# A change to a kernel

A Trainium2 kernel in raw Bass. Each change is traced through the code before it is run; then its result is given, and at the end why.

## The inputs

From the reference program:

~~~python
kernel_name = 'mk_sandwich_d1_jaxref_r4_c83c6a'
~~~

The reference program's inputs, by name, type and shape:

~~~text
L0_attn_x: float32 [1, 4096, 512]
L0_attn_A_log: float32 [512, 16]
L0_attn_D_skip: float32 [512]
L0_attn_W_x: float32 [512, 96]
L0_attn_W_dt: float32 [64, 512]
L0_attn_b_dt: float32 [512]
L0_ffn_gate_w: float32 [512, 8]
L0_ffn_w1: float32 [8, 512, 2048]
L0_ffn_b1: float32 [8, 2048]
L0_ffn_w2: float32 [8, 2048, 512]
L0_ffn_b2: float32 [8, 512]
L0_ffn_wd: float32 [8, 512, 32]
L0_ffn_wu: float32 [8, 32, 512]
L0_ffn_sw1: float32 [512, 2048]
L0_ffn_sb1: float32 [2048]
L0_ffn_sw2: float32 [2048, 512]
L0_ffn_sb2: float32 [512]
L0_ffn_swd: float32 [512, 32]
L0_ffn_swu: float32 [32, 512]
~~~

## The kernel

This version passes the check below. Parts that the changes do not touch are left out, as marked.

~~~python
from contextlib import ExitStack
import concourse.bass as bass
from concourse import mybir
F32 = mybir.dt.float32
F32R = mybir.dt.float32r
I32 = mybir.dt.int32
ALU = mybir.AluOpType
ACT = mybir.ActivationFunctionType
AXX = mybir.AxisListType.X
P = 128
T, D = 4096, 512
NS, RANK = 16, 64
DT = D // P
# ... lines 14 to 16 left out
NT = T // P
E, K = 8, 2
CAP = int(T * 1.25 / E)
SLOTS = K * CAP
FF, LR = 4 * D, 32
FC = FF // P
# ... lines 23 to 31 left out
def pass_gate(eng, sem, value, gate):
    after(eng, sem, value)
    eng.sem_inc(gate, 1)
def prepare(nc, sem, const, early, x, A_log, D_skip, W_x, W_dt, b_dt, dt_d, dtx_d, bc_d, xT_d):
    ident, A_neg, eps, Dg = const["ident"], const["A_neg"], const["eps"], const["Dg"]
    NX = RANK + 2 * NS
    XR = 3
    with ExitStack() as ctx:
        def sb(name, shape, dt=F32):
            return ctx.enter_context(nc.sbuf_tensor(name, shape, dt))
# ... lines 42 to 57 left out
        psT = [ctx.enter_context(nc.psum_tensor(f"a_psT{q}", [P, CH], F32)) for q in range(2)]
        psX = ctx.enter_context(nc.psum_tensor("a_psX", [P, CH], F32))
        psZ = ctx.enter_context(nc.psum_tensor("a_psZ", [P, DT, CH], F32))
# ... lines 61 to 65 left out
        s_st, s_mv, s_sd, s_neg, s_rs, s_nm = (
            sem(f"a_{n}") for n in ("stats", "meanvar", "var_eps", "minus_mean", "rstd", "nmr"))
# ... lines 68 to 290 left out
NU = NS * DT
U_RING, PR_RING = 6, 5
U_LEAD = 5
WIDE = 117
J = FC + 1
BT = 4
# ... lines 297 to 333 left out
def mix(nc, sem, const, early, x, dt_d, dtx_d, bc_d, xT_d, w, ws_d, lgT_d, x1_d, xt_d, sh_d):
# ... lines 335 to 338 left out
    with ExitStack() as ctx:
        def sb(name, shape, dt=F32):
            return ctx.enter_context(nc.sbuf_tensor(name, shape, dt))
# ... lines 342 to 356 left out
        carry, b1T = few[:, 0:NU], few[:, NU:NU + FC]
# ... lines 358 to 363 left out
        psY = ctx.enter_context(nc.psum_tensor("b_psY", [P, CT, P], F32))
        psH = ctx.enter_context(nc.psum_tensor("b_psH", [P, CH], F32))
        psS = [ctx.enter_context(nc.psum_tensor(f"b_psS{t}", [P, D], F32)) for t in range(BT)]
# ... lines 367 to 369 left out
        s_ys, s_st, s_mv, s_sd, s_rs, s_nm, s_yn, s_st2, s_mv1, s_sd2, s_rs2, s_nm2 = (
            sem(f"b_{n}") for n in ("y_out", "stats", "meanvar", "var_eps", "rstd", "nmr", "normed", "stats2",
                                    "meanvar_x1", "var_eps2", "rstd2", "nmr2"))
# ... lines 373 to 377 left out
        s_xn, s_T, s_xhi, s_xlo = (sem(f"b_{n}") for n in ("x_normed", "x_turned", "x_hi", "x_lo"))
# ... lines 379 to 381 left out
        s_mm1, s_ev, s_g, s_h0a, s_h0, s_hh, s_hl, s_mm2, s_yev = (
            sem(f"b_{n}") for n in ("hidden", "hidden_out", "gelu", "low_rank_hi", "low_rank_h", "h_hi", "h_lo", "mm2",
                                    "shared_out"))
# ... lines 385 to 961 left out
SB = T // (BT * P)
ST = SLOTS // P
EB = ((0, 2), (2, 4), (6, 4))
# ... lines 965 to 968 left out
FRONT, FRONT_0 = (2, 6, 10, 14), (15, 16)
BATCH = 8
# ... lines 971 to 978 stand in the diff
WEIGH_AT = (4, 6, 8, 10)
TG2 = 2
PAIRS = NT // TG2
# ... lines 982 to 989 left out
    def sb(name, shape, dt, where):
        return where.enter_context(nc.sbuf_tensor(name, shape, dt))
# ... lines 992 to 998 left out
    return dict(sums_of=sums_of, x1_of=x1_of, W1=(W1h, W1l), W2=(W2h, W2l))
def experts(nc, sem, const, w, ws_d, lgT_d, x1_d, xt_d, acc_d, w_d, out_d):
    ident, eps, mv1 = const["ident"], const["eps"], const["mv_x1"]
    wgt = const["wgt"]
    with ExitStack() as ctx:
        def sb(name, shape, dt=F32, where=ctx):
            return where.enter_context(nc.sbuf_tensor(name, shape, dt))
# ... lines 1006 to 1023 left out
        rt = ExitStack()
        OH = sb("OH", [P, K, NT, E], F32, rt)
        RA = sb("RA", [P, K, NT, E], F32, rt)
        RB = sb("RB", [P, K, NT, E], F32, rt)
        U, ones = sb("U", [P, P], F32, rt), sb("ones", [P, P], F32, rt)
        lg = sb("lg", [P, NT, E], F32, rt)
        m8, r8, w8 = sb("m8", [P, NT], F32, rt), sb("r8", [P, NT], F32, rt), sb("w8", [P, E], F32, rt)
        mx, pos = sb("mx", [P, K, NT], F32, rt), sb("pos", [P, K, NT], F32, rt)
# ... lines 1032 to 1037 stand in the diff
        weight_rows = ones[0:K * NT, :]
        late = RB[:, 1, :, :].rearrange("p t e -> p (t e)").bitcast(I32)
        row_i = late[:, 0:K * NT].rearrange("p (k t) -> p k t", k=K)
# ... lines 1041 to 1048 left out
        late_x.close()
        Xa = (sb("Xah", [P, DT, 512], F32R), sb("Xal", [P, DT, 512], F32R))
# ... lines 1051 to 1057 stand in the diff
        st = tail[:, 0:24].rearrange("p (q t n) -> p q t n", q=2, t=TG2)
        mv = tail[:, 24:40].rearrange("p (q t n) -> p q t n", q=4, t=TG2)
        sd, rs, nm = (tail[:, 40 + 8 * i:48 + 8 * i].rearrange("p (q t) -> p q t", q=4) for i in range(3))
        half = mv1[:, 0, :]
        flat = "p k t e -> p (k t e)"
        fresh = xrow[0][:, :]
        OH_t, RA_t, RB_t = (OH[:, :, :, :].rearrange("p k t e -> p k e t"),
                            RA[:, :, :, :].rearrange(flat).rearrange("p (k e t) -> p k e t", k=K, e=E),
                            RB[:, :, :, :].rearrange(flat).rearrange("p (k e t) -> p k e t", k=K, e=E))
        psH = [ctx.enter_context(nc.psum_tensor(f"c_psH{q}", [P, 512], F32)) for q in range(2)]
        psT = [ctx.enter_context(nc.psum_tensor(f"c_psT{q}", [P, DT, P], F32)) for q in range(2)]
        psY = [ctx.enter_context(nc.psum_tensor(f"c_psY{t}", [P, D], F32)) for t in range(BT)]
# ... lines 1070 to 1073 left out
        s_wg = [sem(f"c_weights_gathered{k}") for k in range(len(EB))]
        s_wT, s_wTc, s_wst, s_b2w = (sem(f"c_{n}") for n in ("weights_turned", "weights_rows", "weights_stored", "b2_weighed"))
        s_spare, s_slots, s_sidx, s_share = (
            sem(f"c_{n}") for n in ("spare_rows", "slot_rows", "scatter_rows", "share"))
        s_whi, s_wlo = sem("c_weights_hi"), sem("c_weights_lo")
        s_bin, s_bt, s_b1, s_b2 = (sem(f"c_{n}") for n in ("b1_in", "b1_turned", "b1", "b2"))
        s_T, s_xhi, s_xlo = (sem(f"c_{n}") for n in ("turned", "x_hi", "x_lo"))
        s_mm1, s_gelu, s_hhi, s_hlo, s_mm2, s_yev = (
            sem(f"c_{n}") for n in ("hidden", "gelu", "h_hi", "h_lo", "mm2", "y_out"))
        s_lin, s_lT, s_lg = (sem(f"c_{n}") for n in ("logits_in", "logits_turned", "logits"))
# ... lines 1084 to 1090 stand in the diff
        d_in, d_out = ([sem(f"d_pair_{n}{q}") for q in range(4)] for n in ("in", "stored"))
        d_rows = [sem(f"d_rows_gathered{m}") for m in range(LASTS)]
# ... lines 1093 to 1114 left out
            return 2 * P + (b % 4 // 2 * 2 + b // 4) * BT * E
        def shared(b):
# ... lines 1117 to 1123 stand in the diff
            r = raw[w_ % RING]
            if w_ < 2:
# ... lines 1126 to 1143 left out
        def weights_of(e):
            def at(a):
                return a[bass.ds(e, 1), :, :].rearrange("o r c -> (o r) c")
            return at(w["w1"]), at(w["w2"]), at(w["wd"]), at(w["wu"])
        def first_piece(s):
            return (s - 1) * PIECES
        def first_round(s):
# ... lines 1151 to 1163 stand in the diff
                after_j = (at_k, j + 1) if j + 1 < J else (at_k + 1, 0)
                if after_j[0] == k:
                    steps.setdefault(after_j[1], []).append(lambda g=g: pair(g))
            for m, j in enumerate(ROW_AT):
                if k == 2:
                    steps.setdefault(j + 1, []).append(lambda m=m: row(m))
            return steps
        @block.sync
        def _(sp):
            def load_chunk(s, wset, j):
                for w_ in pieces_of(j):
                    pass_gate(sp, s_wlo, first_piece(s) + w_ - RING + 1, g_sp)
                    src, view = piece(wset, w_)[:2]
                    if w_ in (2, 3):
                        for g in range(2):
                            sp.dma_start(view[g * LR:(g + 1) * LR, :], src).then_inc(s_raw[w_ % RING], 16)
                        view = view[2 * LR:L3, :]
                    sp.dma_start(view, src).then_inc(s_raw[w_ % RING], 16)
            def load_pieces(s, wset):
                for j in range(J):
                    load_chunk(s, wset, j)
            def bias2(e, at):
                pass_gate(sp, s_b2w, at["t0"], g_sp)
                sp.dma_start(b2bc[:, :], w["b2"][bass.ds(e, 1), :].rearrange("o d -> (o d)").partition_broadcast(P))\
                    .then_inc(s_b2, 16)
            sp.dma_start(raw[0][:, 0:P], w["b1"].rearrange("e (c p) -> (e c) p", p=P)).then_inc(s_bin, 16)
            sp.dma_start(raw[1][0:FC, 0:P], w["sb1"].rearrange("(c p) -> c p", p=P)).then_inc(s_bin, 16)
            for b in range(SB):
# ... lines 1192 to 1202 stand in the diff
                sp.dma_start(pairs[q][0][:, :, :], pair_rows(acc_d, g)).then_inc(d_in[q], 16)
# ... lines 1204 to 1209 left out
            sp.wait_ge(s_mm1, (expert(E - 1, 0)["B"] + 1) * J)
# ... lines 1211 to 1227 left out
        def _(act):
            def convert(s, w_, used=None):
# ... lines 1230 to 1234 left out
                nc.scalar.copy(hi, view).then_inc(s_whi, 1)
            def convert_chunk(s, j, old=None):
                for w_ in pieces_of(j):
                    convert(s, w_, None if old is None else old["B"] * J + j + 1)
            def x_hi(at, xb, used, t):
                act.wait_ge(s_T, at["x0"] + t + 1)
                if used is not None:
                    after(act, s_mm1, used)
                nc.scalar.copy(X[xb][0][:, :, t * P:(t + 1) * P], psT[t % 2][:, :, :]).then_inc(s_xhi, 1)
            def weigh_bias(at, t):
                if at["gathered"]:
# ... lines 1246 to 1252 stand in the diff
                    act.wait_ge(s_share, 1)
# ... lines 1254 to 1260 left out
            def norm_pair(g):
                i, n = unit(g)
                for t in range(n):
                    normed(i, pairs[PAIR_SLOT[g]][0][:, t, :], t, n)
# ... lines 1265 to 1271 stand in the diff
                    after(act, s_hlo, G + j)
                    if j == 0:
                        nc.scalar.activation(h32[0:L3, 0:n * P], psH[0][0:L3, 0:n * P], ACT.Gelu).then_inc(s_gelu, 1)
                    else:
                        nc.scalar.activation(h32[:, 0:n * P], psH[j % 2][:, 0:n * P], ACT.Gelu, bias=b1[:, j - 1:j])
                        after(act, s_mm2, G + j - 1 if j >= 2 else G)
                        nc.scalar.activation(hh[j % 2][:, 0:n * P], psH[j % 2][:, 0:n * P], ACT.Gelu,
                                             bias=b1[:, j - 1:j]).then_inc(s_gelu, 1)
                    if nxt and j - 1 in front and front.index(j - 1) < nxt[0]["n"]:
# ... lines 1281 to 1290 stand in the diff
                if nxt and J - 1 in front:
                    x_hi(*nxt, front.index(J - 1))
            act.wait_ge(s_bt, 1)
            nc.scalar.copy(b1T[:, 0:E * FC], psT[0][:, 0, 0:E * FC]).then_inc(s_b1, 1)
            nc.scalar.copy(b1T[:, E * FC:], psT[0][:, 1, 0:FC]).then_inc(s_b1, 1)
# ... lines 1296 to 1299 left out
            def store_weights():
                act.wait_ge(s_wT, 1)
# ... lines 1302 to 1308 stand in the diff
                for o in range(BATCH):
                    t = i * BATCH % NT + o
                    high = high1[:, i % 2, o, :]
                    last = nc.scalar.mul(high, high.bitcast(F32), tok_f[:, t:t + 1])
                last.then_inc(s_high, 1)
# ... lines 1314 to 1332 stand in the diff
            nc.scalar.activation(sd[:, 0, 1:2], eps, ACT.Sqrt)
# ... lines 1334 to 1339 left out
        def _(pool):
            def gather(e, k, t):
                at = expert(e, k)
                pass_gate(pool, s_T, at["x0"] + t - 1, g_pool)
                nc.gpsimd.indirect_dma_start(
                    out=xrow[t % 2][:, :], out_offset=None, in_=xt_d[:, :],
                    in_offset=bass.IndirectOffsetOnAxis(ap=idx[:, EB[k][0] + t:EB[k][0] + t + 1], axis=0),
                    bounds_check=T - 1).then_inc(s_xg[t % 2], 16)
            def slots_known(e):
                pass_gate(pool, s_idx, e + 1, g_pool)
            def store_shared(b):
                for t in range(BT):
                    pool.wait_ge(s_yev, t + 1)
# ... lines 1353 to 1355 left out
            def gathers(e, k, ts):
                for t in ts:
# ... lines 1358 to 1372 stand in the diff
                for t in range(EB[k][1]):
                    i = Y_TILE[k][t]
                    pass_gate(pool, s_yev, at["t0"] + t + 1, g_pool)
                    nc.gpsimd.indirect_dma_start(
                        out=acc_d[:, :],
                        out_offset=bass.IndirectOffsetOnAxis(ap=sidx[:, EB[k][0] + t:EB[k][0] + t + 1], axis=0),
                        in_=yst[i][:, :], in_offset=None, bounds_check=T + SLOTS - 1,
                        compute_op=ALU.add).then_inc(s_yst[i], 16)
# ... lines 1381 to 1399 left out
            for e in range(E):
                nc.gpsimd.memset(w8[:, e:e + 1], float(E - e)).then_inc(s_rc, 1)
# ... lines 1402 to 1406 left out
            nc.gpsimd.memset(fresh.rearrange("p (x t) -> p x t", t=NT)[:, :, 0:1], 0.0).then_inc(s_rc, 1)
# ... lines 1408 to 1411 left out
            pool.wait_ge(s_wst, K * 16)
            gather_weights(0, 0)
            gathers(0, 1, range(2))
# ... lines 1415 to 1420 stand in the diff
                gathers(e, 2, range(2, 4))
                gather_weights(e, 2)
                slots_known(e + 1)
                gathers(e + 1, 0, range(2))
                gather_weights(e + 1, 0)
                scatter(e, 1)
                gathers(e + 1, 1, range(2))
                scatter(e, 2)
                gathers(e + 1, 1, range(2, 4))
                gather_weights(e + 1, 1)
# ... lines 1431 to 1441 left out
            def gather_last(m):
                col = EB[1][0] + m
                pool.wait_ge(s_mm1, expert(E - 1, 2)["B"] * J + m + 2)
                for out, table in ((sums_of[m], acc_d), (x1_of[m], x1_d)):
                    nc.gpsimd.indirect_dma_start(
                        out=out[:, :], out_offset=None, in_=table[0:T, :],
                        in_offset=bass.IndirectOffsetOnAxis(ap=idx[:, col:col + 1], axis=0),
                        bounds_check=T - 1).then_inc(d_rows[m], 16)
            def scatter_last(m):
                col = EB[1][0] + m
                pool.wait_ge(d_x, tiles_before(PAIRS + m) + 1)
                nc.gpsimd.indirect_dma_start(
                    out=out_d[:, :],
# ... lines 1455 to 1461 stand in the diff
            gathers(E - 1, 2, range(2, 3))
# ... lines 1463 to 1483 left out
        def _(dve):
            def x_lo(at, xb, t):
                dve.wait_ge(s_xhi, at["x0"] + t + 1)
                cols = slice(t * P, (t + 1) * P)
                nc.vector.tensor_tensor(X[xb][1][:, :, cols], psT[t % 2][:, :, :], X[xb][0][:, :, cols].bitcast(F32),
                                        ALU.subtract).then_inc(s_xlo, 1)
            def leave(at, t):
                dve.wait_ge(s_mm2, (at["B"] + 1) * J)
                dve.wait_ge(s_b2w, at["t0"] + t + 1)
                out, scale = y_out(at, t)
                nc.vector.scalar_tensor_tensor(out, psY[t][:, :], scale, out, ALU.mult, ALU.add).then_inc(s_yev, 1)
            def lows(s, j):
                for w_ in pieces_of(j):
                    _, _, hi, lo, view = piece(SHARED_W, w_)
                    if w_ in (2, 3):
# ... lines 1499 to 1505 stand in the diff
                    after(dve, s_mm2, G + j - 1 if j >= 2 else G)
                    dve.wait_ge(s_gelu, G + j + 1)
                    if j == 0:
                        two, third = ((slice(*r), a[1]) for r in ((0, 2 * LR), (2 * LR, L3)))
                        nc.vector.tensor_copy(hh[0][two], h32[two])
                        nc.vector.tensor_copy(hl[0][third], h32[third]).then_inc(s_hhi, 1)
                        dve.wait_ge(s_hhi, at["B"] + 1)
                        nc.vector.tensor_tensor(hh[0][third], h32[third], hl[0][third].bitcast(F32), ALU.subtract)\
                            .then_inc(s_hlo, 1)
                    else:
                        nc.vector.tensor_tensor(hl[j % 2][a], h32[a], hh[j % 2][a].bitcast(F32), ALU.subtract)\
                            .then_inc(s_hlo, 1)
                    if late is not None and j == 0:
                        for t in (2, 3):
                            leave(late, t)
                    if nxt and j - 1 in front and front.index(j - 1) < nxt[0]["n"]:
                        x_lo(*nxt, front.index(j - 1))
# ... lines 1523 to 1532 stand in the diff
                    for t in range(2):
                        leave(at, t)
            count = [0]
            def step(ins):
                count[0] += 1
                ins.then_inc(s_v, 1)
                dve.wait_ge(s_v, count[0])
# ... lines 1540 to 1543 left out
            def less_max():
                dve.wait_ge(s_lg, SB)
# ... lines 1546 to 1553 left out
            def pick(k):
                step(v.tensor_reduce(wgt[:, k, :], lg[:, :, :], AXX, ALU.max))
                step(v.tensor_tensor(RB[:, k, :, :], lg[:, :, :], over_e(wgt[:, k, :]), ALU.is_equal))
                step(v.tensor_tensor(RB[:, k, :, :], RB[:, k, :, :], w8b, ALU.mult))
                step(v.tensor_reduce(mx[:, k, :], RB[:, k, :, :], AXX, ALU.max))
            def mark(k):
                step(v.tensor_tensor(OH[:, k, :, :], RB[:, k, :, :], over_e(mx[:, k, :]), ALU.is_equal))
                if k + 1 < K:
                    step(v.scalar_tensor_tensor(lg[:, :, :], OH[:, k, :, :], -2.0, lg[:, :, :], ALU.mult, ALU.add))
                else:
                    assert count[0] == PICKED
            def totals():
                dve.wait_ge(s_cum, 1)
                dve.wait_ge(s_cf, 2)
                step(v.tensor_copy(RB_t, psT[1][:, :, :].rearrange("p a b -> p (a b)")
                                   .rearrange("p (k t e) -> p k e t", k=K, e=E)))
# ... lines 1570 to 1575 stand in the diff
                step(v.tensor_tensor(RA_t, RA_t, psT[0][:, :, :].rearrange("p a b -> p (a b)")
                                     .rearrange("p (k t e) -> p k e t", k=K, e=E), ALU.add))
                step(v.tensor_tensor(RA_t, RA_t, OH_t, ALU.mult))
                step(v.tensor_reduce(pos[:, :, :], RA_t.rearrange("p k e t -> p k t e"), AXX, ALU.add))
            def table_rows():
                keep, row, far = (RB[:, 0, i * 8:(i + 1) * 8, :].rearrange("p (k a) e -> p k (a e)", k=K)
# ... lines 1582 to 1591 stand in the diff
                step(v.tensor_scalar(hl_i[:, 0, :, :], row_i, P.bit_length() - 1, None,
                                     ALU.logical_shift_right))
# ... lines 1594 to 1607 stand in the diff
                def spread(a, n):
                    return a.unsqueeze(2).to_broadcast([P, BATCH, n])
# ... lines 1610 to 1613 left out
                v.tensor_tensor(high, counts(E * ST), spread(hl_f[:, 0, k, r], E * ST), ALU.is_equal).then_inc(s_heq, 1)
                v.tensor_tensor(low, counts(P), spread(hl_f[:, 1, k, r], P), ALU.is_equal).then_inc(s_low, 1)
            def find_slots():
# ... lines 1617 to 1628 stand in the diff
                dve.wait_ge(s_slots, 3)
            def logits():
                dve.wait_ge(s_lT, 2)
                for b in range(SB):
                    o = logit_column(b)
# ... lines 1634 to 1644 stand in the diff
                for t in range(n):
# ... lines 1646 to 1692 left out
            def steps_of(k):
                steps = step_after(k, add_pair, add_rows)
# ... lines 1695 to 1697 left out
                if k == 2:
                    for m, j in enumerate(ROW_AT):
                        steps.setdefault(j, []).append(lambda m=m: sum_rows(m))
                    for o, j in enumerate(FILL_AT):
# ... lines 1702 to 1714 stand in the diff
            run(expert(e, 2), late=expert(e, 1), extra=steps_of(2), leaves=False)
# ... lines 1716 to 1724 left out
        def _(pe):
            def turn(at, t):
                pe.wait_ge(s_xg[t % 2], (at["x0"] // 2 + t // 2 + 1) * 16)
# ... lines 1728 to 1739 left out
            def run(at, xb, s, lead=None, nxt=None, extra=None, final=False, front=FRONT):
# ... lines 1741 to 1743 left out
                def up(j):
# ... lines 1745 to 1750 left out
                    if j == 0:
                        if at["gathered"]:
                            pe.wait_ge(s_xlo, at["x0"] + n)
# ... lines 1754 to 1759 left out
                def down(j):
# ... lines 1761 to 1763 left out
                    for t in range(n):
# ... lines 1765 to 1771 stand in the diff
                        for i, (a, b) in enumerate(((hh, wh), (hh, wl), (hl, wh))):
                            last = nc.tensor.matmul(psY[t][:, :], a[j % 2][:, c], b,
                                                    start=False, stop=(j == J - 1 and i == 2))
                        if final and j == J - 1 and t < n - 1:
                            last.then_inc(d_done, 1)
                    last.then_inc(d_done if final and j == J - 1 else s_mm2, 1)
# ... lines 1778 to 1818 left out
            def add_slots(i):
                pe.wait_ge(s_low, i + 1)
                pe.wait_ge(s_high, i + 1)
                for o in range(BATCH):
                    last = nc.tensor.matmul(psT[0][:, 0, 0:E * ST], low1[:, i % 2, o, :], high1[:, i % 2, o, :],
                                            start=(i == 0 and o == 0), stop=(i == BATCHES - 1 and o == BATCH - 1))
                last.then_inc(s_add, 1)
            steps = {0: [turn_logits], 3: [cumulate], 6: [turn_weights], FRONT_0[0] - 1: [lambda: pe.wait_ge(s_wTc, 1)]}
            for i, j in enumerate(BATCH_AT):
# ... lines 1828 to 1836 stand in the diff
_INS = dict(x="L0_attn_x", A_log="L0_attn_A_log", D_skip="L0_attn_D_skip", W_x="L0_attn_W_x", W_dt="L0_attn_W_dt",
            b_dt="L0_attn_b_dt", gate="L0_ffn_gate_w", w1="L0_ffn_w1", b1="L0_ffn_b1", w2="L0_ffn_w2", b2="L0_ffn_b2",
            wd="L0_ffn_wd", wu="L0_ffn_wu", sw1="L0_ffn_sw1", sb1="L0_ffn_sb1", sw2="L0_ffn_sw2", sb2="L0_ffn_sb2",
            swd="L0_ffn_swd", swu="L0_ffn_swu")
def program(nc, a, out):
    with ExitStack() as ctx:
        def sem(name):
            return ctx.enter_context(nc.semaphore(name))
        def dram(name, shape, dt=F32):
            return nc.dram_tensor(name, shape, dt).ap()
        dt_d, dtx_d = dram("dt_d", (DT, P, T)), dram("dtx_d", (DT, P, T))
# ... lines 1848 to 1854 stand in the diff
        const["wgt"] = ctx.enter_context(nc.sbuf_tensor("wgt", [P, K, NT], F32))
# ... lines 1856 to 1889 left out
            const["slots"] = kept_tile("slot_rows", [P, 2, E * ST], F32)
# ... lines 1891 to 1911 left out
~~~

## The check

Each version is built for the chip and then run in the instruction-level simulator with its race detector on. The run must end, and the outputs must be finite and agree with the reference within bounds. A version can fail by a data race, a semaphore race, a deadlock, NaN or inf, wrong values, a read of memory that it has not written, or a refusal by the build. The simulator fills memory that was never written with NaN and refuses most reads of bytes that still belong to an earlier tile.

## Change 1, to the kernel above

~~~diff
--- before.py
+++ after.py
@@ -971,8 +971,8 @@
 BATCHES = K * NT // BATCH
 BATCH_AT = (6, 7, 8, 9, 10, 11, 12, 12)
 PICKED = 4 + 6 * K
-TRAIL = 2
-REST_AT = (1, 3)
+TRAIL, LATE_TRAIL = 2, 6
+LEAN = 3
 Y_TILE = ((0, 1), (2, 3, 0, 1), (2, 3, 0, 1))
 Y_TURN = ((0, 0), (0, 0, 1, 1), (1, 1, 2, 2))
 Y_USES = (3, 3, 2, 2)
@@ -1032,6 +1032,10 @@
         tok, tok_f = sb("tok", [P, NT], I32, rt), sb("tok_f", [P, NT], F32, rt)
         spare = sb("spare", [P, E * ST], F32, rt)
         count_f = sb("count_f", [P, P], F32, rt)
+        kept_of, base_of = sb("kept_of", [P, K, E], F32, rt), sb("base_of", [P, K, E], F32, rt)
+        held, lean, place, first_of = (sb(n, [P, E], F32, rt) for n in ("held", "lean", "place", "first_of"))
+        lone = sb("lone", [P, 4], F32, rt)
+        expert_at = sb("expert_at", [P, E], I32, rt)
         low1 = sb("low_one_hot", [P, 2, BATCH, P], F32R, rt)
         high1 = sb("high_one_hot", [P, 2, BATCH, E * ST], F32R, rt)
         count_i = RA[:, :, :, :].rearrange("p k t e -> p (k t e)").bitcast(I32)[:, 0:P]
@@ -1051,7 +1055,7 @@
         X = (Xa, Xb, (sb("Xch", [P, DT, 256], F32R), sb("Xcl", [P, DT, 256], F32R)))
         biases, slots, few = const["biases"], const["slots"], const["lists"]
         b1T, b1e = biases[:, 0:(E + 1) * FC], biases[:, (E + 1) * FC:(E + 2) * FC]
-        slot_g, slot_s = slots[:, 0, :], slots[:, 1, :]
+        slot_w, slot_s = slots[:, 0, :], slots[:, 1, :]
         idx, sidx = few[:, 0:ST].bitcast(I32), few[:, ST:2 * ST].bitcast(I32)
         wsl = few[:, 2 * ST:3 * ST]
         tail = wgt[:, :, :].rearrange("p k t -> p (k t)")
@@ -1084,7 +1088,7 @@
         s_rc, s_v, s_ex, s_cum, s_rows, s_low, s_high, s_add, s_idx = (
             sem(f"c_{n}") for n in ("router_consts", "router_step", "router_exp", "cumulated",
                                     "rows", "low_one_hot", "high_one_hot", "slots_added", "expert_slots"))
-        s_heq = sem("c_high_equal")
+        s_heq, s_order = sem("c_high_equal"), sem("c_expert_order")
         s_cf, s_st = sem("c_counts"), sem("c_slot_tokens")
         s_b1e = sem("c_b1_expert")
         g_sp, g_pool, g_pe, g_act, g_dve = (sem(f"c_gate_{n}") for n in ("sp", "pool", "pe", "act", "dve"))
@@ -1117,7 +1121,22 @@
             return dict(B=0, t0=0, n=BT, gathered=False, k=2)
         def expert(e, k):
             o, n = EB[k]
-            return dict(B=e * 3 + 1 + k, t0=e * ST + BT + o, x0=e * ST + o, n=n, gathered=True, e=e, k=k)
+            less = int(e >= LEAN)
+            return dict(B=e * 3 + 1 + k - less, t0=e * ST + BT + o - 2 * less, x0=e * ST + o - 2 * less, n=n, gathered=True,
+                        e=e, k=k, before=2 if k == 1 and e != LEAN else 4)
+        def first_k(e):
+            return 1 if e == LEAN else 0
+        def first(e):
+            return expert(e, first_k(e))
+        def slot_columns(e, k):
+            o, n = EB[k]
+            o += e * ST - (EB[0][1] if e == LEAN else 0)
+            return range(o, o + n)
+        def weights_in(e, k):
+            return (e + 1 - (k == 0 and e >= LEAN)) * EB[k][1] * 16
+        def rest_of(e):
+            n = TRAIL if e else LATE_TRAIL
+            return {1 + (2 * i if e else i): J - n + i for i in range(n)}
         X_OF = (2, 0, 1)
         def piece(wset, w_):
             W1, W2, WD, WU = wset
@@ -1151,13 +1170,13 @@
             return (s - 1) * (PIECES // RING)
         SHARED_W = (w["sw1"], w["sw2"], w["swd"], w["swu"])
         def added(e, i):
-            return (1 + e * Y_USES[i]) * 16
+            return (1 + e * Y_USES[i] - (e > LEAN and i < 2)) * 16
         def y_out(at, t):
             k = at["k"]
             return yst[Y_TILE[k][t]][:, :], wsl[:, EB[k][0] + t:EB[k][0] + t + 1]
         def y_free(e, k, t):
             i = Y_TILE[k][t]
-            return i, (1 + e * Y_USES[i] + Y_TURN[k][t]) * 16
+            return i, (1 + e * Y_USES[i] + Y_TURN[k][t] - (e >= LEAN and i < 2)) * 16
         def step_after(k, pair, row):
             steps = {}
             for g, (at_k, j) in enumerate(PAIR_AT):
@@ -1192,11 +1211,11 @@
                 sp.dma_start(logits_in(b), lgT_d[:, b * BT * P:(b + 1) * BT * P]).then_inc(s_lin, 16)
             sp.dma_start(b2bc[:, :], w["sb2"].partition_broadcast(P)).then_inc(s_b2, 16)
             sp.wait_ge(s_bt, 1)
-            load_pieces(1, weights_of(0))
-            bias2(0, expert(0, 0))
-            for e in range(1, E):
-                load_pieces(e + 1, weights_of(e))
-                bias2(e, expert(e, 0))
+            sp.wait_ge(s_order, 1)
+            of = [sp.value_load(expert_at[0:1, e:e + 1], min_val=0, max_val=E - 1) for e in range(E)]
+            for e in range(E):
+                load_pieces(e + 1, weights_of(of[e]))
+                bias2(of[e], first(e))
             def load_pair(g):
                 q, n = pair_use(g)
                 after(sp, d_out[q], n * 16)
@@ -1246,7 +1265,7 @@
                     e, k = at["e"], at["k"]
                     i, free = y_free(e, k, t)
                     pass_gate(act, s_b2, (e + 2) * 16, g_act)
-                    pass_gate(act, s_wg[k], (e + 1) * EB[k][1] * 16, g_act)
+                    pass_gate(act, s_wg[k], weights_in(e, k), g_act)
                     pass_gate(act, s_yst[i], free, g_act)
                 else:
                     act.wait_ge(s_b2, 16)
@@ -1265,7 +1284,7 @@
             def norm_rows(m):
                 i, n = unit(m=m)
                 normed(i, last_y(m)[:, :], 0, n)
-            def run(at, b1, nxt=None, wset=None, rest=None, extra=None, weigh=True, front=FRONT):
+            def run(at, b1, nxt=None, wset=None, rest=None, extra=None, weigh=True, front=FRONT, trail=TRAIL):
                 G, n = at["B"] * J, at["n"]
                 for j in range(J):
                     act.wait_ge(s_mm1, G + j + 1)
@@ -1281,10 +1300,10 @@
                         x_hi(*nxt, front.index(j - 1))
                     if weigh and j in WEIGH_AT and WEIGH_AT.index(j) < n:
                         weigh_bias(at, WEIGH_AT.index(j))
-                    if wset is not None and j >= TRAIL:
-                        convert_chunk(wset, j - TRAIL, at)
-                    if rest is not None and j in REST_AT:
-                        convert_chunk(rest[0], J - TRAIL + REST_AT.index(j), rest[1])
+                    if wset is not None and j >= trail:
+                        convert_chunk(wset, j - trail, at)
+                    if rest is not None and j in rest_of(rest[0] - 1):
+                        convert_chunk(rest[0], rest_of(rest[0] - 1)[j], rest[1])
                     if extra and j in extra:
                         for part in extra[j]:
                             part()
@@ -1302,7 +1321,8 @@
                 nc.scalar.copy(weight_rows, psT[1][0:K * NT, 0, :]).then_inc(s_wTc, 1)
                 act.wait_ge(s_wTc, 1)
                 for k in range(K):
-                    act.dma_start(w_d[k].rearrange("(r p) o -> r (p o)", p=P), weight_rows[k * NT:(k + 1) * NT, :])\
+                    act.dma_start(w_d[k * T:(k + 1) * T, :].rearrange("(r p) o -> r (p o)", p=P),
+                                  weight_rows[k * NT:(k + 1) * NT, :])\
                         .then_inc(s_wst, 16)
             def weigh_one_hots(i):
                 act.wait_ge(s_heq, i + 1)
@@ -1314,19 +1334,26 @@
             steps = {1: [exponentials], 7: [store_weights]}
             for i, j in enumerate(BATCH_AT):
                 steps.setdefault(j, []).append(lambda i=i: weigh_one_hots(i))
-            run(shared(SB - 1), b1T[:, E * FC:], nxt=(expert(0, 0), X_OF[0], None), front=FRONT_0, wset=1, extra=steps)
+            run(shared(SB - 1), b1T[:, E * FC:], nxt=(expert(0, 0), X_OF[0], None), front=FRONT_0, wset=1, extra=steps,
+                trail=LATE_TRAIL)
+            act.wait_ge(s_order, 1)
+            of = [act.value_load(expert_at[0:1, e:e + 1], min_val=0, max_val=E - 1) for e in range(E)]
             def expert_blocks(e, last=False):
                 def nxt(e_, k):
-                    return (expert(e_, k), X_OF[k], (expert(e_, k)["B"] - 2) * J + 1)
-                pass_gate(act, s_gelu, expert(e, 0)["B"] * J, g_act)
-                nc.scalar.copy(b1e[:, :], b1T[:, bass.ds(e * FC, FC)]).then_inc(s_b1e, 1)
+                    return (expert(e_, k), X_OF[k], (expert(e_, k)["B"] - (1 if e_ == LEAN else 2)) * J + 1)
+                rest = (e + 1, expert(e - 1, 2) if e else shared(SB - 1))
+                pass_gate(act, s_gelu, first(e)["B"] * J, g_act)
+                nc.scalar.copy(b1e[:, :], b1T[:, bass.ds(of[e] * FC, FC)]).then_inc(s_b1e, 1)
                 act.wait_ge(s_b1e, e + 1)
-                run(expert(e, 0), b1e, nxt=nxt(e, 1), rest=(e + 1, expert(e - 1, 2) if e else shared(SB - 1)))
-                run(expert(e, 1), b1e, nxt=nxt(e, 2), extra=step_after(1, norm_pair, norm_rows) if last else None)
+                if e == LEAN:
+                    run(expert(e, 1), b1e, nxt=nxt(e, 2), rest=rest)
+                else:
+                    run(expert(e, 0), b1e, nxt=nxt(e, 1), rest=rest)
+                    run(expert(e, 1), b1e, nxt=nxt(e, 2), extra=step_after(1, norm_pair, norm_rows) if last else None)
                 if last:
                     run(expert(e, 2), b1e, extra=step_after(2, norm_pair, norm_rows), weigh=False)
                 else:
-                    run(expert(e, 2), b1e, nxt=nxt(e + 1, 0), wset=e + 2)
+                    run(expert(e, 2), b1e, nxt=nxt(e + 1, first_k(e + 1)), wset=e + 2)
             for e in range(E - 1):
                 expert_blocks(e)
             expert_blocks(E - 1, last=True)
@@ -1358,15 +1385,16 @@
                     gather(e, k, t)
             def gather_weights(e, k):
                 o, n = EB[k]
-                pass_gate(pool, s_yev, expert(e - 1, k)["t0"] + n, g_pool)
-                for t in range(n):
+                one_ago = e - 2 if k == 0 and e == LEAN + 1 else e - 1
+                pass_gate(pool, s_yev, expert(one_ago, k)["t0"] + n, g_pool)
+                for t, col in enumerate(slot_columns(e, k)):
                     nc.gpsimd.indirect_dma_start(
-                        out=wsl[:, o + t:o + t + 1], out_offset=None, in_=w_d[(o + t) * P // CAP][:, :],
-                        in_offset=bass.IndirectOffsetOnAxis(ap=idx[:, o + t:o + t + 1], axis=0),
-                        bounds_check=T - 1).then_inc(s_wg[k], 16)
+                        out=wsl[:, o + t:o + t + 1], out_offset=None, in_=w_d[:, :],
+                        in_offset=bass.IndirectOffsetOnAxis(ap=slot_w[:, col:col + 1].bitcast(I32), axis=0),
+                        bounds_check=K * T - 1).then_inc(s_wg[k], 16)
             def scatter(e, k):
                 at = expert(e, k)
-                if k == 0:
+                if k == first_k(e):
                     pass_gate(pool, s_sidx, e + 1, g_pool)
                     for i in range(4):
                         pass_gate(pool, s_yst[i], added(e, i), g_pool)
@@ -1415,6 +1443,29 @@
             store_shared(SB - 1)
             gathers(0, 1, range(2, 4))
             gather_weights(0, 1)
+            def into_lean(e):
+                gathers(e, 2, range(2))
+                scatter(e, 0)
+                gathers(e, 2, range(2, 4))
+                gather_weights(e, 2)
+                slots_known(e + 1)
+                gathers(e + 1, 1, range(2))
+                scatter(e, 1)
+                gathers(e + 1, 1, range(2, 4))
+                gather_weights(e + 1, 1)
+                gathers(e + 1, 2, range(2))
+                scatter(e, 2)
+            def from_lean(e):
+                gathers(e, 2, range(2, 4))
+                gather_weights(e, 2)
+                slots_known(e + 1)
+                gathers(e + 1, 0, range(2))
+                gather_weights(e + 1, 0)
+                scatter(e, 1)
+                gathers(e + 1, 1, range(2))
+                scatter(e, 2)
+                gathers(e + 1, 1, range(2, 4))
+                gather_weights(e + 1, 1)
             def steady(e):
                 gathers(e, 2, range(2))
                 scatter(e, 0)
@@ -1455,7 +1506,12 @@
                     out_offset=bass.IndirectOffsetOnAxis(ap=sidx[:, col:col + 1], axis=0),
                     in_=last_y(m)[:, :], in_offset=None, bounds_check=T + SLOTS - 1).then_inc(d_end, 16)
             for e in range(E - 1):
-                steady(e)
+                if e == LEAN - 1:
+                    into_lean(e)
+                elif e == LEAN:
+                    from_lean(e)
+                else:
+                    steady(e)
             gathers(E - 1, 2, range(2))
             scatter(E - 1, 0)
             gather_weights(E - 1, 2)
@@ -1499,7 +1555,7 @@
                         hi, view = lo, view[0:LR, :]
                     dve.wait_ge(s_whi, first_piece(s) + w_ + 1)
                     nc.vector.tensor_tensor(lo, view, hi.bitcast(F32), ALU.subtract).then_inc(s_wlo, 1)
-            def run(at, nxt=None, wset=None, rest=None, extra=None, late=None, leaves=True, front=FRONT):
+            def run(at, nxt=None, wset=None, rest=None, extra=None, late=None, leaves=True, front=FRONT, trail=TRAIL):
                 G, n = at["B"] * J, at["n"]
                 for j in range(J):
                     a = (slice(0, P), slice(0, n * P))
@@ -1523,10 +1579,10 @@
                     if extra and j in extra:
                         for part in extra[j]:
                             part()
-                    if wset is not None and j >= TRAIL:
-                        lows(wset, j - TRAIL)
-                    if rest is not None and j in REST_AT:
-                        lows(rest, J - TRAIL + REST_AT.index(j))
+                    if wset is not None and j >= trail:
+                        lows(wset, j - trail)
+                    if rest is not None and j in rest_of(rest - 1):
+                        lows(rest, rest_of(rest - 1)[j])
                 if nxt and J - 1 in front:
                     x_lo(*nxt, front.index(J - 1))
                 if leaves:
@@ -1570,6 +1626,36 @@
             def sums():
                 step(v.tensor_tensor_scan(RA[:, :, :, :].rearrange(flat), fresh, RB[:, :, :, :].rearrange(flat), 0.0,
                                           ALU.mult, ALU.add))
+            def order():
+                held_b = lone[:, 0:1].to_broadcast([P, E])
+                least_b = lone[:, 1:2].to_broadcast([P, E])
+                step(v.tensor_scalar(kept_of[:, :, :], RA_t[:, :, :, NT - 1], float(CAP), None, ALU.min))
+                step(v.tensor_tensor(held[:, :], kept_of[:, 0, :], kept_of[:, 1, :], ALU.add))
+                step(v.tensor_reduce(lone[:, 0:1], held[:, :], AXX, ALU.min))
+                step(v.tensor_tensor(held[:, :], held[:, :], held_b, ALU.is_equal))
+                step(v.tensor_tensor(held[:, :], held[:, :], w8[:, :], ALU.mult))
+                step(v.tensor_reduce(lone[:, 1:2], held[:, :], AXX, ALU.max))
+                step(v.tensor_tensor(lean[:, :], held[:, :], least_b, ALU.is_equal))
+                step(v.scalar_tensor_tensor(place[:, :], w8[:, :], float(LEAN - E), lean[:, :], ALU.add, ALU.mult))
+                step(v.tensor_tensor(place[:, :], place[:, :], w8[:, :], ALU.subtract))
+                step(v.tensor_scalar(place[:, :], place[:, :], float(E), None, ALU.add))
+                step(v.tensor_scalar(place[:, LEAN:LEAN + 1], lone[:, 1:2], -1.0, float(E), ALU.mult, ALU.add))
+                v.tensor_copy(expert_at[:, :], place[:, :]).then_inc(s_order, 1)
+            def bases():
+                firsts = kept_of[:, 0, :]
+                step(v.tensor_scalar(base_of[:, 0, :], place[:, :], float(SLOTS), None, ALU.mult))
+                step(v.tensor_tensor(base_of[:, 1, :], base_of[:, 0, :], firsts, ALU.add))
+                step(v.tensor_tensor(held[:, :], firsts, lean[:, :], ALU.mult))
+                step(v.tensor_reduce(lone[:, 2:3], held[:, :], AXX, ALU.add))
+                step(v.tensor_tensor(first_of[:, :], kept_of[:, 0, LEAN:LEAN + 1].to_broadcast([P, E]), firsts,
+                                     ALU.subtract))
+                step(v.tensor_tensor(first_of[:, :], first_of[:, :], lean[:, :], ALU.mult))
+                step(v.tensor_tensor(first_of[:, :], first_of[:, :], firsts, ALU.add))
+                step(v.tensor_copy(first_of[:, LEAN:LEAN + 1], lone[:, 2:3]))
+                step(v.tensor_scalar(first_of[:, :], first_of[:, :], float(T + 1), None, ALU.add))
+                step(v.tensor_tensor(RB[:, :, :, :], OH[:, :, :, :],
+                                     base_of[:, :, :].unsqueeze(2).to_broadcast([P, K, NT, E]), ALU.mult))
+                step(v.tensor_reduce(mx[:, :, :], RB[:, :, :, :], AXX, ALU.add))
             def places():
                 step(v.tensor_tensor(RA[:, :, :, :].rearrange(flat), RA[:, :, :, :].rearrange(flat),
                                      RB[:, :, :, :].rearrange(flat), ALU.subtract))
@@ -1582,10 +1668,7 @@
                                   for i in range(3))
                 step(v.tensor_scalar(keep, pos[:, :, :], float(CAP), None, ALU.is_lt))
                 step(v.tensor_tensor(wgt[:, :, :], wgt[:, :, :], keep, ALU.mult))
-                for k in range(K):
-                    step(v.tensor_scalar(row[:, k, :], mx[:, k, :], -float(SLOTS), float(E * SLOTS + k * CAP),
-                                         ALU.mult, ALU.add))
-                step(v.tensor_tensor(row, row, pos[:, :, :], ALU.add))
+                step(v.tensor_tensor(row, mx[:, :, :], pos[:, :, :], ALU.add))
                 step(v.tensor_scalar(far, keep, -float(E * SLOTS), float(E * SLOTS), ALU.mult, ALU.add))
                 step(v.tensor_tensor(far, far, row, ALU.add))
                 step(v.tensor_copy(row_i, far))
@@ -1594,14 +1677,15 @@
                 step(v.tensor_scalar(hl_i[:, 1, :, :], row_i, P - 1, None, ALU.bitwise_and))
                 v.tensor_copy(hl_f[:, :, :, :], hl_i[:, :, :, :]).then_inc(s_rows, 1)
             def expert_slots(e):
-                pass_gate(dve, s_T, expert(e, 0)["x0"], g_dve)
-                if not (isinstance(e, int) and e == 0):
-                    pass_gate(dve, s_wg[2], e * EB[2][1] * 16, g_dve)
-                v.tensor_copy(idx[:, :], slot_g[:, bass.ds(e * ST, ST)]).then_inc(s_idx, 1)
+                pass_gate(dve, s_T, first(e)["x0"], g_dve)
+                c, n = (EB[1][0], ST - EB[0][1]) if e == LEAN else (0, ST)
+                v.tensor_scalar(idx[:, c:ST], slot_w[:, e * ST:e * ST + n].bitcast(I32), T - 1, None, ALU.bitwise_and)\
+                    .then_inc(s_idx, 1)
             def scatter_rows(e):
                 for i in range(4):
                     pass_gate(dve, s_yst[i], added(e, i), g_dve)
-                v.tensor_copy(sidx[:, :], slot_s[:, bass.ds(e * ST, ST)]).then_inc(s_sidx, 1)
+                c, n = (EB[1][0], ST - EB[0][1]) if e == LEAN else (0, ST)
+                v.tensor_copy(sidx[:, c:ST], slot_s[:, e * ST:e * ST + n]).then_inc(s_sidx, 1)
             def one_hots(i):
                 k, r = i * BATCH // NT, slice(i * BATCH % NT, i * BATCH % NT + BATCH)
                 low, high = low1[:, i % 2, :, :], high1[:, i % 2, :, :]
@@ -1617,12 +1701,17 @@
                 dve.wait_ge(s_add, BATCHES)
                 v.tensor_copy(slot_s[:, :], psT[0][:, 0, 0:E * ST]).then_inc(s_st, 1)
                 dve.wait_ge(s_st, 1)
-                v.tensor_scalar(slot_g[:, :], slot_s[:, :], -1.0, 0.0, ALU.add, ALU.max).then_inc(s_st, 1)
-                dve.wait_ge(s_st, 2)
-                expert_slots(0)
+                v.tensor_scalar(slot_w, slot_s[:, :], -1.0, 0.0, ALU.add, ALU.max).then_inc(s_st, 1)
                 dve.wait_ge(s_spare, 1)
                 v.tensor_copy(spare[:, :], spare[:, :].bitcast(I32)).then_inc(s_slots, 1)
                 dve.wait_ge(s_slots, 1)
+                second = RA[:, :, :, :].rearrange(flat)[:, 2 * K * NT:2 * K * NT + E * ST]
+                v.tensor_tensor(second.rearrange("p (e s) -> p e s", e=E), spare[:, :].rearrange("p (e s) -> p e s", e=E),
+                                first_of[:, :].unsqueeze(2).to_broadcast([P, E, ST]), ALU.is_ge).then_inc(s_st, 1)
+                dve.wait_ge(s_st, 3)
+                v.scalar_tensor_tensor(slot_w.bitcast(I32), second, float(T), slot_w, ALU.mult, ALU.add).then_inc(s_st, 1)
+                dve.wait_ge(s_st, 4)
+                expert_slots(0)
                 v.scalar_tensor_tensor(spare[:, :], slot_s[:, :], 0.0, spare[:, :], ALU.is_equal, ALU.mult).then_inc(s_slots, 1)
                 dve.wait_ge(s_slots, 2)
                 v.scalar_tensor_tensor(slot_s[:, :], slot_s[:, :], -1.0, spare[:, :], ALU.add, ALU.add).then_inc(s_slots, 1)
@@ -1634,11 +1723,12 @@
                     v.tensor_copy(lg[:, b * BT:(b + 1) * BT, :].rearrange("p t e -> p (t e)"),
                                   logits_out(b)[:, o:o + BT * E]).then_inc(s_lg, 1)
             routing = {0: [logits, less_max], 1: [probabilities, lambda: pick(0), lambda: mark(0)],
-                       2: [lambda: pick(1), lambda: mark(1)], 3: [totals, sums], 4: [places], 5: [table_rows]}
+                       2: [lambda: pick(1), lambda: mark(1)], 3: [totals, sums], 4: [order, places], 5: [bases, table_rows]}
             for i, j in enumerate(BATCH_AT):
                 routing.setdefault(j, []).append(lambda i=i: one_hots(i))
             routing[BATCH_AT[-1] + 1] = [find_slots]
-            run(shared(SB - 1), nxt=(expert(0, 0), X_OF[0]), front=FRONT_0, wset=1, extra=routing)
+            run(shared(SB - 1), nxt=(expert(0, 0), X_OF[0]), front=FRONT_0, wset=1, extra=routing,
+                trail=LATE_TRAIL)
             def stats(i, n, tile_of):
                 q = i % 4
                 after(dve, d_nm, i - 3)
@@ -1702,13 +1792,16 @@
                         steps.setdefault(j, []).append(lambda o=o: fill_rows(BT + o))
                 return steps
             def first_block(e):
-                run(expert(e, 0), late=expert(e - 1, 2), nxt=(expert(e, 1), X_OF[1]), rest=e + 1,
+                k = first_k(e)
+                run(expert(e, k), late=expert(e - 1, 2), nxt=(expert(e, k + 1), X_OF[k + 1]), rest=e + 1,
                     extra={12: (lambda: scatter_rows(e),)})
             for e in range(E - 1):
                 first_block(e)
-                run(expert(e, 1), nxt=(expert(e, 2), X_OF[2]))
+                if e != LEAN:
+                    run(expert(e, 1), nxt=(expert(e, 2), X_OF[2]))
                 expert_slots(e + 1)
-                run(expert(e, 2), late=expert(e, 1), nxt=(expert(e + 1, 0), X_OF[0]), wset=e + 2)
+                k = first_k(e + 1)
+                run(expert(e, 2), late=expert(e, 1), nxt=(expert(e + 1, k), X_OF[k]), wset=e + 2)
             e = E - 1
             first_block(e)
             run(expert(e, 1), nxt=(expert(e, 2), X_OF[2]), extra=steps_of(1))
@@ -1765,7 +1858,7 @@
                         c = slice(t * P, (t + 1) * P)
                         if j == 0:
                             if at["gathered"]:
-                                pe.wait_ge(s_yev, at["t0"] - (2 if at["k"] == 1 else 4) + min(t, 1 if at["k"] == 1 else 3) + 1)
+                                pe.wait_ge(s_yev, at["t0"] - at["before"] + min(t, at["before"] - 1) + 1)
                             last = nc.tensor.matmul(psY[t][:, :], hh[0][0:L3, c], L2[:, :], start=True, stop=False)
                             continue
                         wh, wl = W2h[:, j - 1, :], W2l[:, j - 1, :]
@@ -1828,9 +1921,10 @@
                 steps.setdefault(j + 1, []).append(lambda i=i: add_slots(i))
             run(shared(SB - 1), 1, 0, lead=turn_biases, nxt=expert(0, 0), front=FRONT_0, extra=steps)
             def expert_blocks(e, last=False):
-                run(expert(e, 0), X_OF[0], e + 1, nxt=expert(e, 1))
+                if e != LEAN:
+                    run(expert(e, 0), X_OF[0], e + 1, nxt=expert(e, 1))
                 run(expert(e, 1), X_OF[1], e + 1, nxt=expert(e, 2))
-                run(expert(e, 2), X_OF[2], e + 1, nxt=None if last else expert(e + 1, 0), final=last)
+                run(expert(e, 2), X_OF[2], e + 1, nxt=None if last else first(e + 1), final=last)
             for e in range(E - 1):
                 expert_blocks(e)
             expert_blocks(E - 1, last=True)
@@ -1848,7 +1942,7 @@
         bc_d, xT_d = dram("bc_d", (2 * NS, T)), dram("xT_d", (DT, P, T))
         ws_d, lgT_d = dram("ws_d", (2 * FC, P, 2, D)), dram("lgT_d", (E, T))
         x1_d, xt_d, acc_d = dram("x1_d", (T, D)), dram("xt_d", (T, D)), dram("acc_d", (T + SLOTS, D))
-        w_d = [dram(f"w{k}_d", (T, 1)) for k in range(K)]
+        w_d = dram("w_d", (K * T, 1))
         const = {n: ctx.enter_context(nc.sbuf_tensor(n, s, d)) for n, s, d in (
             ("ident", [P, P], F32), ("eps_row", [P, LINE], F32), ("mv_x1", [P, NT, 2], F32))}
         const["eps"] = const["eps_row"][:, 0:1]
~~~

### Trace

1. Hunks in order.
 - Constants: `TRAIL, LATE_TRAIL = 2, 6`, `LEAN = 3`; `REST_AT` goes.
 - New rt tiles: `kept_of`, `base_of`, `held`, `lean`, `place`, `first_of`, `lone`, `expert_at`.
 - `slot_g` becomes `slot_w`; `s_order` is added.
 - `expert()` renumbers B, t0, x0 and gains `before`; `first`, `slot_columns`, `weights_in`, `rest_of` are new; `added` and `y_free` are shifted.
 - SP and ACT read `expert_at` into registers; weights, b2 and b1 are picked through them.
 - ACT, DVE, PE: expert 3 runs blocks 1 and 2 only. `trail` and `rest` schedules change.
 - Pool: weights are gathered from one `w_d` (K*T, 1) by `slot_w`; `into_lean` and `from_lean` are added.
 - DVE: `order` and `bases` are added; `table_rows`, `expert_slots`, `scatter_rows` and `find_slots` change, and the `s_wg[2]` gate goes.

2. Does the arithmetic of `order` give a permutation? `w8[e]` = 8−e, and `lean` is one-hot at the smallest index with the least kept count. For the lean expert, (w8+3−8)−w8+8 = 3; for others 8−w8 = e. Then `place[:, LEAN:LEAN+1]` = 8−least = the lean index. This is a swap, its own inverse, so the copy to `expert_at` is correct; if expert 3 is itself lean it remains 3. The input `RA_t[:, :, :, NT-1]` is the inclusive total, because `routing` has `4: [order, places]` and `places` subtracts later. Every dependent instruction stands behind a `step` wait.

3. Can the lean expert hold more than its 8 tiles? At most 8192 assignments are spread over 8 experts, so the minimum is at most 1024 = 8·128. Its rows start at 3·1280, hence columns 30..37. `slot_columns(3,1)` gives o = 2+30−2 = 30, so 30..33; block 2 gives 34..37. `idx[:, 2:10]` receives `slot_w[:, 30:38]`. The widths agree.

4. Rows: `base_of[:,1]` adds the kept first choices, so an expert's slots are dense, at most 1280. Dropped rows are at least 10240, whose high part is at least 80 and matches no column. Second-choice test: the final expression `slot_s - 1 + spare` requires spare = T+1+slot, and `first_of` is count+T+1 per place. At the lean index it holds `firsts[3]`, at 3 it holds `lone[2]` = firsts[lean]. `is_ge` is right. The weight index is then token or token+4096, within `K * T - 1`; and `bitwise_and` with 4095 recovers the token.

5. Is `find_slots` ordered? `slot_w` is written with `s_st` at 2, `second` at 3, then `wait_ge(s_st, 3)`, the in-place combine to 4, `wait_ge(s_st, 4)`, then `expert_slots(0)`. The Vector page of the Trainium skill warns that same-engine read-after-write needs a semaphore; each of these has one. `first_of` was stepped long before. `second` is 80 floats at RA columns 128..207; RA holds 512. The last one-hots precede `s_add` reaching 8, so an alias of their inputs would already be read.

6. Block numbers. expert(2,2): B=9, t0=30, x0=26. expert(3,1): B=9+1+1−1=10, t0=34, x0=30. expert(3,2): B=11, x0=34. expert(4,0): B=12, x0=38, t0=42. All follow on contiguously, and x0 stays even, so `xrow[t % 2]` and `x0 // 2` hold. PE's `before`: block 10 follows four tiles, so it waits 34−4+t+1 and gets 31..34, the leaves of (2,2). Tiles 2 and 3 leave in DVE's j==0, which needs the first hidden chunk, finished mm2 and the biases ACT weighed in block 9; no cycle.

7. X reuse with one block missing. Xa was last read by (2,1), B=8. ACT's `used` for (3,1) is (10−1)·17+1 = 154, past 153. Xb for (3,2): 10·17+1 = 171, past (2,2)'s 170. expert(4,0) uses Xc, last read in B=7, with 171 required. Each threshold is already reached by j=0 of the block issuing it, so it cannot stall.

8. Does yst counting survive? Tile 0 has 1+9 = 10 increments before expert 3, one store and nine scatters; `y_free(3,1,2)` = 1+9+1−1 = 10. For (3,2) tile 0: 11. For (4,0): 1+12−1 = 12, and `added(4,0)` also 12, `added(3,0)` 10. Tiles 2 and 3: 7, 8, 9 in turn. `weights_in(4,0)` = 4·2·16, and four such gathers exist. The counts match.

9. Pool queue order, as a possible deadlock. In `into_lean(2)`: `slots_known(3)` needs s_T 30, met in block 8; gathers (3,1) need up to 32; gathers (3,2) tiles 0 and 1 need 33 and 34, turned late in block 9, which needs no scatter(2,2). Then scatter(2,2) needs leaves of block 9's end and block 10's j=0. ACT's bias for (3,1) at j=4 needs those scatters, after j=0. In `from_lean(3)`: gathers (3,2) tiles 2, 3 need 35, 36 in block 10; `slots_known(4)` needs 38, the last turn in block 10; gathers (4,0) need 37, 38; gw(4,0) looks at (2,0), done. scatter(3,1) needs `s_sidx` 4, set at j=12 of block 10 after expert 2's scatters, then block 11's bias can proceed. Every tile of expert 3 is gathered and scattered once. No cycle appears.

10. Removed gate on `s_wg[2]`: it protected `idx` from rewriting under weight gathers. They now read `slot_w`, which nothing printed rewrites after `find_slots`. X gathers are covered by s_T ≥ first(e) x0, as a turn waits `s_xg`. wsl columns keep the `s_yev` gate.

11. Conversion schedule. Shared block: j=6..16 converts chunks 0..10; expert(0,0) j=1..6 converts 11..16, each before PE reaches it. Later sets: chunks 0..14, then `{1: 15, 3: 16}`. ACT and DVE use the same map. SP waits `s_order` from DVE j=4, before any chunk is needed at j=6. So the late load start makes no cycle.

12. Who protects `expert_at`, a tile of rt? DVE writes it, `s_order` releases SP and ACT. ACT reads after its shared block and before its own expert writes; SP reads before loading the weights that later work needs. The overlay lines are left out. Are the register-held `bass.ds` operands legal? b1, w and b2 were already sliced with `bass.ds`; the register supply for eight values per engine is not shown. New tiles total 304 bytes a partition; the sum cannot be formed from the printed lines.

13. Forecast: counts, indices and queue orders agree at LEAN and both neighbours. The riskiest access is the weight gather through `slot_w`, closed by `dve.wait_ge(s_st, 4)` before `s_idx` rises. The residual risk is in hidden overlays and register allocation. A pass is expected.

Verdict before the run: it passes the check (chance of passing: 77 in 100).

### Result

The version deadlocked.

~~~text
DeadlockException: Deadlock detected!
simulate(): machine quiescent with 19 timeline(s) still parked — deadlock:
  Core 0: SP waits for DVE, DVE waits for ACT, ACT waits for SP.
  Core 0: SP is stuck at I-17611 (EventSemaphore, just before kernel.py:1200): c_weights_lo (Sem149) is 30 and must be >= 31. DVE I-25199 (TensorTensor, kernel.py:1557) would add 1, but DVE is stuck at it; 257 more instructions would add to it.
  Core 0: DVE is stuck at I-25199 (TensorTensor, kernel.py:1557): c_weights_hi (Sem148) is 30 and must be >= 31. ACT I-19894 (TensorCopy, kernel.py:12
~~~

## Trying a fix

SP waits for `s_wlo` 31, the 30 being `c_weights_lo`; DVE's `lows` waits for `s_whi` 31, also at 30. The message names ACT's copy as the next increment, but is cut before ACT's wait. That wait is likely `s_b2` in `weigh_bias`. With `LATE_TRAIL`, `expert(0, 0)` converts chunks 11..16 at j=1..6. At j=4 `weigh_bias` stands before `convert_chunk` and needs `s_b2` 32. SP issues that bias only after all set 1 pieces, whose last ones need conversions behind ACT's wait. Formerly chunk 16 was converted at j=3. Step 11 missed this. A repair must load the first bias before chunks 11..16, leaving the schedule alone. Later sets still finish at j=3, so their order holds.

~~~diff
--- before.py
+++ after.py
@@ -1214,5 +1214,10 @@
             sp.wait_ge(s_order, 1)
             of = [sp.value_load(expert_at[0:1, e:e + 1], min_val=0, max_val=E - 1) for e in range(E)]
-            for e in range(E):
+            wset0 = weights_of(of[0])
+            for j in range(J):
+                if j == J - LATE_TRAIL:
+                    bias2(of[0], first(0))
+                load_chunk(1, wset0, j)
+            for e in range(1, E):
                 load_pieces(e + 1, weights_of(of[e]))
                 bias2(of[e], first(e))
~~~

Chunks 0..10 are everything the shared block converts, and SP loads them before the bias. `bias2` then waits for `s_b2w` 4, which ACT reaches at j=10 of that block without chunks 11..16, so the move adds no cycle. `s_b2` still reaches 32 once, after the shared reads of `b2bc`. The expert's j=4 wait no longer depends on later conversions. Hidden overlays and the lean block's untested queue order remain the main risk. Chance of passing: 74 in 100.

The patched version passed the check.

The message is cut before ACT's wait, but the patch moves only the first `b2` load, so its pass bears out that this wait was the one for `s_b2`. No second fault shows; the patched version was not run on a chip. The patch cures the fault and keeps the change. In exchange, the loads of those six chunks now stand behind the `s_b2w` gate of `bias2`. Another place to mend would be `rest_of(0)`, finishing its chunks by j=3; that was not tried. The "must" above is stricter than needed: with the schedule left alone, the bias only has to stand before the first load whose `s_wlo` gate counts 31 or more, the one at which SP stuck.

## Why change 1 failed

A wait can be met only if the DMA that raises its semaphore does not stand, in the program order of the engine that issues it, behind a wait that needs, directly or through other engines, work which the waiting engine does only later. A ring adds such waits: a load queued beyond the ring's depth needs earlier pieces converted. `REST_AT = (1, 3)` kept the old order safe.

A chip would likely hang as well (not run): these are waits in the program, and the Trainium skill's page on debugging hangs names unsatisfiable semaphore waits as a cause.

The trace in hindsight. Step 11 went wrong where it ended "So the late load start makes no cycle". It tested when PE needs a chunk and when `s_order` lets SP start, but not what else stands in ACT's loop between those conversions.

The printed `run` puts `weigh_bias(at, WEIGH_AT.index(j))` ahead of the `rest` conversion. The two tiles of `expert(0, 0)` use the first two entries of `WEIGH_AT = (4, 6, 8, 10)`, and both fall inside the new j = 1 to 6. The SP hunk shows `bias2` behind the whole piece loop, so the printed lines were enough to see the order. Whether the ring still holds back the last loads at j=4 turns on `RING`, whose value is in the left-out lines; the message shows that it does.

Step 9 looked for cycles from Pool's queue, and step 13 named the weight gather as the riskiest access. The block numbers of step 6 and the counts of step 8 hold on recount.

To carry over. When a change delays work that frees a load ring, check every wait that the engines doing this work meet before the last of it, for a DMA queued behind those same loads. The code's program order on each engine decides it.
